# A change to a kernel

A Trainium2 kernel in Tile for eight cores. Each change is traced through the code before it is run; then its result is given, and at the end why.

## The inputs

From the reference program:

~~~python
kernel_name = 'mk_xattn_ffn_d1_seqx_r4_57e658'
~~~

The reference program's inputs, by name, type and shape, before any split over the cores:

~~~text
x: bfloat16 [4, 512, 256]
ctx_1024: bfloat16 [4, 1601, 256]
L0_xattn_Wq: bfloat16 [256, 256]
L0_xattn_bq: bfloat16 [256]
L0_xattn_Wk: bfloat16 [256, 256]
L0_xattn_bk: bfloat16 [256]
L0_xattn_Wv: bfloat16 [256, 256]
L0_xattn_bv: bfloat16 [256]
L0_xattn_Wo: bfloat16 [256, 256]
L0_xattn_bo: bfloat16 [256]
L0_ffn_gate_w: bfloat16 [8, 256]
L0_ffn_w_up: bfloat16 [8, 768, 256]
L0_ffn_w_down: bfloat16 [8, 256, 384]
L0_ffn_sg_gate: bfloat16 [384, 256]
L0_ffn_sg_up: bfloat16 [384, 256]
L0_ffn_sg_down: bfloat16 [256, 384]
~~~

## The kernel

This version passes the check below.

~~~python
from concourse import bass, mybir
from concourse.libnrt import PhysicalAddress
from concourse.masks import make_identity
from concourse.replica_groups import get_dma_mask_from_physical, logical_to_physical_core_id
F32 = mybir.dt.float32
BF = mybir.dt.bfloat16
I32 = mybir.dt.int32
ACTF = mybir.ActivationFunctionType
ALU = mybir.AluOpType
def input_shard_spec():
    b = ("core_a", "core_b")
    return {"x": (b, None, None), "ctx_1024": (b, None, None)}
def kernel(tc, ins, outs):
    nc = tc.nc
    out = outs[0]
    x_d = ins["x"]
    ctx_d = ins["ctx_1024"]
    import contextlib
    with contextlib.ExitStack() as st:
        cst = st.enter_context(tc.sbuf_pool(name="cst", bufs=1))
        wk = st.enter_context(tc.sbuf_pool(name="wk", bufs=2))
        hp = st.enter_context(tc.sbuf_pool(name="hp", bufs=3))
        po = st.enter_context(tc.psum_pool(name="po", bufs=1))
        pa = contextlib.ExitStack()
        ps = pa.enter_context(tc.psum_pool(name="ps", bufs=3))
        ET = mybir.EngineType
        startup = contextlib.ExitStack()
        startup.enter_context(tc.manual_schedule(engines={ET.Pool, ET.PE, ET.DVE, ET.Activation}))
        warm = cst.tile([128, 512], BF, name="warm")
        nc.vector.memset(warm[:], 0.0)
        par_v = nc.vector.snap(nc.vector.partition_id() & 1)
        xa = cst.tile([128, 2, 2, 256], BF, name="xa")
        xv = x_d[0].rearrange("(t p two) d -> p t two d", t=2, p=128, two=2)
        nc.sync.dma_start(out=xa[:, 0, :, :], in_=xv[:, 0, :, :])
        ctxT = cst.tile([128, 2, 512], BF, name="ctxT")
        wnat = {}
        def load_w(n, eng):
            t = cst.tile([128, 2, 256], BF, name="nat" + n)
            eng.dma_start(out=t[:], in_=ins["L0_xattn_" + n].rearrange("(c p) d -> p c d", p=128))
            wnat[n] = t
        load_w("Wk", nc.sync)
        load_w("Wq", nc.sync)
        load_w("Wv", nc.sync)
        nc.sync.dma_start_transpose(out=ctxT[:], in_=ctx_d[0, 0:512, :])
        nc.sync.dma_start(out=xa[:, 1, :, :], in_=xv[:, 1, :, :])
        bqkv = cst.tile([128, 3, 2], BF, name="bqkv")
        bo_bc = cst.tile([128, 256], BF, name="bo_bc")
        gate_n = cst.tile([128, 256], BF, name="gate_n")
        nc.gpsimd.memset(gate_n[:], 0.0)
        load_w("Wo", nc.sync)
        def load_b(i, n):
            nc.gpsimd.dma_start(out=bqkv[:, i, :], in_=ins["L0_xattn_" + n].rearrange("(c p) -> p c", p=128))
        acw = cst.tile([128, 1], F32, name="acw")
        nc.vector.memset(acw[:], 0.0)
        nc.scalar.activation(out=acw[:], in_=acw[:], func=ACTF.Exp)
        hm = cst.tile([128, 8], F32, name="hm")
        nc.gpsimd.memset(hm[:], 1.0)
        nc.gpsimd.affine_select(out=hm[:], in_=hm[:], compare_op=ALU.is_ge, fill=0.0, base=0,
                                pattern=[[-16, 8]], channel_multiplier=1)
        nc.gpsimd.affine_select(out=hm[:], in_=hm[:], compare_op=ALU.is_ge, fill=0.0, base=15,
                                pattern=[[16, 8]], channel_multiplier=-1)
        hm2 = cst.tile([128, 2], F32, name="hm2")
        nc.vector.reduce_sum(out=hm2[:], in_=hm[:].rearrange("p (q r) -> p r q", r=2), axis=mybir.AxisListType.X)
        hmB = cst.tile([128, 2, 128], F32, name="hmB")
        nc.vector.tensor_scalar(out=hmB[:], in0=hm2[:].unsqueeze(2).to_broadcast([128, 2, 128]), scalar1=0.25, scalar2=None, op0=ALU.mult)
        ident = cst.tile([128, 128], BF, name="ident")
        make_identity(nc, ident[:])
        mhalf = cst.tile([128, 2], F32, name="mhalf")
        nc.gpsimd.memset(mhalf[:], -0.5)
        load_b(0, "bk")
        load_b(1, "bq")
        M01 = cst.tile([128, 2, 64], BF, name="M01")
        nc.gpsimd.memset(M01[:], 1.0)
        nc.gpsimd.affine_select(out=M01[:], in_=M01[:], compare_op=ALU.is_ge, fill=0.0, base=0,
                                pattern=[[1, 2], [2, 64]], channel_multiplier=-1)
        PT = [cst.tile([128, 16, 256], BF, name="PT0"), cst.tile([128, 16, 512], BF, name="PT1")]
        V1 = cst.tile([128, 4, 16, 17], BF, name="V1")
        nc.vector.memset(V1[:, :, :, 16:17], 1.0)
        wg, wu, wd = [], [], []
        guT = cst.tile([128, 2, 384], BF, name="sgT")
        uuT = cst.tile([128, 2, 384], BF, name="suT")
        ddT = cst.tile([128, 3, 256], BF, name="sdT")
        nc.sync.dma_start_transpose(out=guT[:], in_=ins["L0_ffn_sg_gate"][:, :])
        nc.sync.dma_start_transpose(out=uuT[:], in_=ins["L0_ffn_sg_up"][:, :])
        nc.sync.dma_start_transpose(out=ddT[:], in_=ins["L0_ffn_sg_down"][:, :])
        wg.append(guT[:, :, :]); wu.append(uuT[:, :, :]); wd.append(ddT[:, :, :])
        upv = ins["L0_ffn_w_up"].rearrange("e r d -> (e r) d")
        dnv = ins["L0_ffn_w_down"].rearrange("e r d -> (e r) d")
        for e, ups, n in ((0, (4,), 4), (4, (2,), 2), (6, (1, 1), 2)):
            dnT = cst.tile([128, 3, 256 * n], BF, name=f"dnT{e}")
            for m in ups:
                upT = cst.tile([128, 2, 768 * m], BF, name=f"upT{len(wg)}")
                nc.sync.dma_start_transpose(out=upT[:], in_=upv[(len(wg) - 1) * 768:(len(wg) - 1 + m) * 768, :])
                for k in range(m):
                    wg.append(upT[:, :, k * 768:k * 768 + 384])
                    wu.append(upT[:, :, k * 768 + 384:k * 768 + 768])
            nc.sync.dma_start_transpose(out=dnT[:], in_=dnv[e * 256:(e + n) * 256, :])
            for k in range(n):
                wd.append(dnT[:, :, k * 256:(k + 1) * 256])
        def layernorm(src, dst, tag, src2=None):
            mv = wk.tile([128, 2], F32, name="mv", tag="mv" + tag)
            st6 = wk.tile([128, 6], F32, name="st", tag="st" + tag)
            nc.vector.bn_stats(out=st6[:], in_=src)
            yield
            nc.vector.bn_aggr(out=mv[:], in_=st6[:])
            yield
            ve = wk.tile([128, 1], F32, name="ve", tag="ve" + tag)
            nc.vector.tensor_scalar(out=ve[:], in0=mv[:, 1:2], scalar1=1e-5, scalar2=None, op0=ALU.add)
            rstd = wk.tile([128, 1], F32, name="rstd", tag="rs" + tag)
            nc.gpsimd.tensor_tensor(out=rstd[:], in0=ve[:], in1=mhalf[:, 0:1], op=ALU.pow)
            yield
            nc.vector.tensor_scalar(out=dst, in0=src if src2 is None else src2, scalar1=mv[:, 0:1], scalar2=rstd[:],
                                    op0=ALU.subtract, op1=ALU.mult)
            yield
        pw = ps.tile([128, 512], F32, name="pw", tag="s")
        def fill(n):
            for _ in range(n):
                nc.tensor.matmul(pw[:], warm[:, 0:128], warm[:], start=True, stop=True)
        WT = {}
        def wtrans(n, eng):
            p = ps.tile([128, 2, 256], BF, name="ptr", tag="s")
            for c in range(2):
                for o in range(2):
                    nc.tensor.transpose(p[:, c, o * 128:(o + 1) * 128], wnat[n][:, o, c * 128:(c + 1) * 128], ident[:])
            t = cst.tile([128, 2, 256], BF, name="T" + n)
            if eng is nc.scalar:
                nc.scalar.copy(out=t[:], in_=p[:])
            else:
                nc.vector.tensor_copy(out=t[:], in_=p[:])
            WT[n] = t
        KT = cst.tile([128, 2, 512], BF, name="KT")
        QTm = cst.tile([128, 2, 2, 2, 128], BF, name="QTm")
        b32 = cst.tile([128, 2, 2], F32, name="b32")
        def kproj(o):
            p = ps.tile([128, 512], F32, name="pk", tag="s")
            for c in range(2):
                nc.tensor.matmul(p[:], WT["Wk"][:, c, o * 128:(o + 1) * 128], ctxT[:, c, :], start=c == 0, stop=c == 1)
            nc.scalar.activation(out=KT[:, o, :], in_=p[:], func=ACTF.Identity, bias=b32[:, 0, o:o + 1])
        v_t = {}
        def vevac(kt2, eng):
            (eng.copy if eng is nc.scalar else eng.tensor_copy)(
                out=V1[:, 2 * kt2:2 * kt2 + 2, :, 0:16], in_=v_t[kt2][:].rearrange("p k (h d) -> p k h d", h=16))
        def vproj(kt2):
            p = po.tile([128, 2, 256], F32, name="pv", tag="m")
            for k in range(2):
                kt = kt2 * 2 + k
                for c in range(2):
                    nc.tensor.matmul(p[:, k, :], ctxT[:, c, kt * 128:(kt + 1) * 128], WT["Wv"][:, c, :], start=c == 0, stop=c == 1)
            v_t[kt2] = p
        xn = cst.tile([128, 2, 256], BF, name="xn")
        xnT = cst.tile([128, 2, 2, 128], BF, name="xnT")
        xsel = [xa[:, t, bass.ds(par_v, 1), :][:, 0, :] for t in range(2)]
        pq = [None, None]
        px = [None, None]
        def xtrans(t):
            px[t] = (po if t else ps).tile([128, 2, 128], BF, name="pxt", tag="oy" if t else "s")
            for c in range(2):
                nc.tensor.transpose(px[t][:, c, :], xn[:, t, c * 128:(c + 1) * 128], ident[:])
        def xcopy(t):
            nc.vector.tensor_copy(out=xnT[:, t, :, :], in_=px[t][:])
        def qproj(t):
            pq[t] = po.tile([128, 2, 128], F32, name="pq", tag="oy")
            for o in range(2):
                for c in range(2):
                    nc.tensor.matmul(pq[t][:, o, :], WT["Wq"][:, c, o * 128:(o + 1) * 128], xnT[:, t, c, :], start=c == 0, stop=c == 1)
        def qm(t, o):
            nc.vector.scalar_tensor_tensor(out=QTm[:, t, o, :, :], in0=pq[t][:, o, None, :].to_broadcast([128, 2, 128]),
                                           scalar=b32[:, 1, o:o + 1], in1=hmB[:], op0=ALU.add, op1=ALU.mult)
        for n in (1, 1, 1, 1, 1):
            fill(n)
            pw = ps.tile([128, 512], F32, name="pw", tag="s")
        ln0 = layernorm(xsel[0], xn[:, 0, :], "a0")
        ln1 = layernorm(xsel[1], xn[:, 1, :], "a1")
        next(ln0)
        next(ln0)
        next(ln0)
        load_b(2, "bv")
        for P in PT:
            nc.gpsimd.memset(P[:, :, 0:64].bitcast(F32), 0.0)
        wtrans("Wk", nc.vector)
        next(ln0)
        M = cst.tile([128, 64], BF, name="M")
        nc.vector.tensor_copy(out=M[:], in_=M01[:, bass.ds(par_v, 1), :])
        wtrans("Wq", nc.scalar)
        wtrans("Wv", nc.scalar)
        nc.scalar.dma_start(out=bo_bc[:], in_=ins["L0_xattn_bo"][None, :].to_broadcast([128, 256]))
        xtrans(0)
        xcopy(0)
        nc.vector.tensor_copy(out=b32[:], in_=bqkv[:, 0:2, :])
        next(ln1)
        next(ln1)
        kproj(0)
        qproj(0)
        kproj(1)
        nc.scalar.dma_start(out=gate_n[0:8, :], in_=ins["L0_ffn_gate_w"][:, :])
        par_p = nc.gpsimd.snap(nc.gpsimd.partition_id() & 1)
        xs = cst.tile([128, 2, 256], BF, name="xs")
        for t in range(2):
            nc.gpsimd.tensor_copy(out=xs[:, t, :], in_=xa[:, t, bass.ds(par_p, 1), :][:, 0, :])
        next(ln1)
        qm(0, 0)
        bvT = cst.tile([128, 2, 128], BF, name="bvT")
        nc.gpsimd.tensor_copy(out=bvT[:], in_=bqkv[:, 2, :].unsqueeze(2).to_broadcast([128, 2, 128]))
        xb = cst.tile([128, 256], F32, name="xb")
        bob = cst.tile([128, 256], F32, name="bob")
        def bias(p, start):
            nc.tensor.matmul(p, ident[:], bo_bc[:], start=start, stop=False)
            for c in range(2):
                nc.tensor.matmul(p, bvT[:, c, :], WT["Wo"][:, c, :], start=False, stop=start and c == 1)
        def bias1():
            p = ps.tile([128, 2, 512], F32, name="pbob", tag="s")
            bias(p[:, 0, 0:256], True)
            for c in range(2):
                nc.tensor.matmul(p[:, 1, 8 * c:8 * c + 8], gate_n[:, c * 128:(c + 1) * 128], ident[:, 0:8], start=True, stop=True)
            return p
        def pre(t):
            p = po.tile([128, 256], F32, name="pwo", tag="m")
            if t == 0:
                nc.tensor.matmul(p[:], ident[:], xs[:, 0, :], start=True, stop=False)
                bias(p[:], False)
            return p
        pre_t = {}
        o_ps = [None, None]
        o_t = [None, None]
        s_t = {}
        def korder(t):
            return [1, 0] if t == 0 else [3, 2, 0, 1]
        HEADS1 = [8 * c + 4 * a + 2 * g + r for c in range(2) for a in range(2) for r in range(2) for g in range(2)]
        def heads(t, i):
            return slice(4 * i, 4 * i + 4) if t == 0 else slice(2 * i, 2 * i + 2)
        def scores(t, i):
            if (t, i) == (1, 7):
                s = [pf.tile([128, 512], F32, name="s", tag="gu", bufs=5) for g in range(2)]
            else:
                s = ps.tile([128, 2, 512], F32, name="s", tag="s")
                s_t[t, i] = s
                s = [s[:, g, :] for g in range(2)]
            s_t.setdefault((t, i), s)
            for n, kt in enumerate(korder(t)):
                lo = 64 if n == 0 else 0
                c0, c1 = max(0, 128 * n - 64), 128 * n + 64
                for g in range(2):
                    h = (4 * i + 2 * g) if t == 0 else HEADS1[2 * i + g]
                    c, q, r = h // 8, slice(h % 8 // 2 * 32, h % 8 // 2 * 32 + 32), h % 2
                    lhs = KT[q, c, kt * 128:(kt + 1) * 128]
                    if t == 0:
                        nc.tensor.matmul(s[g][:, 0:384].rearrange("p (h q) -> p h q", h=2)[:, :, c0:c1], lhs,
                                         QTm[q, 0, c, :, lo:128], start=True, stop=True)
                    else:
                        nc.tensor.matmul(s[g][:, c0:c1], lhs, QTm[q, 1, c, r, lo:128], start=True, stop=True)
        def soft(t, i):
            s = s_t.pop((t, i))
            P = PT[t][:, heads(t, i), :]
            if t == 0:
                nc.scalar.activation(out=P[:, :, 64:256].rearrange("p (g h) q -> p g h q", g=2),
                                     in_=s[:, :, 0:384].rearrange("p g (h q) -> p g h q", h=2), func=ACTF.Exp)
            elif i == 7:
                for g in range(2):
                    nc.scalar.activation(out=P[:, g, 64:512], in_=s[g][:, 0:448], func=ACTF.Exp)
            else:
                nc.scalar.activation(out=P[:, :, 64:512], in_=s[:, :, 0:448], func=ACTF.Exp)
        def mask(t, i, eng=nc.vector):
            P = PT[t][:, heads(t, i), :]
            D = P[:, :, 64:192].rearrange("p h (b q) -> p h b q", b=2)
            eng.tensor_tensor(out=D, in0=D, in1=M[:, None, None, :].to_broadcast([128, 4 - 2 * t, 2, 64]),
                                                          op=ALU.mult)
        def pv(t, i):
            ko = korder(t)
            for j in range(16)[heads(t, i)]:
                h = HEADS1[j] if t else j
                for n, kt in enumerate(ko):
                    nc.tensor.matmul(o_ps[t][:, h, :], PT[t][:, j, 128 * n:128 * n + 128], V1[:, kt, h, :],
                                     start=n == 0, stop=n == len(ko) - 1)
        x1 = [cst.tile([128, 256], F32, name=f"x1_{t}") for t in range(2)]
        xT = [cst.tile([128, 2, 128], BF, name=f"xT{t}") for t in range(2)]
        yacc = [cst.tile([128, 256], F32, name=f"yacc{t}") for t in range(2)]
        comb = [cst.tile([128, 8], F32, name=f"comb{t}") for t in range(2)]
        gT = cst.tile([128, 2, 8], BF, name="gT")
        safe = cst.tile([128, 2], BF, name="safe")
        def check(t):
            ge = wk.tile([128, 16], F32, name="ge", tag="ge")
            nc.vector.tensor_scalar(out=ge[:], in0=rsum[t][:], scalar1=1e-25, scalar2=None, op0=ALU.is_ge)
            nc.vector.scalar_tensor_tensor(out=ge[:], in0=rsum[t][:], scalar=1e25, in1=ge[:], op0=ALU.is_le, op1=ALU.mult,
                                           accum_out=safe[:, t:t + 1])
        rsum = [None, None]
        def post(t, On=None):
            fast = On is None
            if fast:
                o = o_ps[t]
                r = wk.tile([128, 16], F32, name="r", tag=f"r{t}")
                nc.vector.reciprocal(out=r[:], in_=o[:, :, 16])
                yield "r"
                On = wk.tile([128, 16, 16], BF, name="On", tag=f"On{t}")
                nc.vector.tensor_tensor(out=On[:], in0=o[:, :, 0:16], in1=r[:].unsqueeze(2).to_broadcast([128, 16, 16]), op=ALU.mult)
                rsum[t] = r
                yield "On"
                p = o_t[t][:, 288:416].bitcast(BF).rearrange("p (c q) -> p c q", c=2)
            else:
                p = po.tile([128, 2, 128], BF, name="pOT", tag="oy")[:]
            Of = On[:].rearrange("p h d -> p (h d)")
            for c in range(2):
                nc.tensor.transpose(p[:, c, :], Of[:, c * 128:(c + 1) * 128], ident[:])
            OT = wk.tile([128, 2, 128], BF, name="OT", tag=f"OT{t}")
            copy = nc.scalar.copy if t and fast else nc.vector.tensor_copy
            copy(out=OT[:], in_=p)
            yield "OT"
            p = pre_t.pop(t, None) or pre(t)
            for c in range(2):
                nc.tensor.matmul(p[:], OT[:, c, :], WT["Wo"][:, c, :], start=t == 1 and c == 0, stop=c == 1)
            if t == 1:
                nc.vector.tensor_tensor(out=x1[t][:], in0=p[:], in1=xb[:], op=ALU.add)
            yield "x1"
            x2 = wk.tile([128, 256], BF, name="x2", tag=f"x2_{t}")
            ln = layernorm(x1[t][:] if t else p[:], x2[:], f"b{t}", x1[t][:])
            next(ln)
            yield "bn"
            next(ln)
            yield "aggr"
            next(ln)
            yield "ve"
            if t == 0:
                nc.vector.tensor_copy(out=x1[t][:], in_=p[:])
            yield "xc"
            next(ln)
            yield "x2"
            p = po.tile([128, 2, 128], BF, name="px2", tag="m")
            for c in range(2):
                nc.tensor.transpose(p[:, c, :], x2[:, c * 128:(c + 1) * 128], ident[:])
            yield "px2"
            copy(out=xT[t][:], in_=p[:])
            yield "xT"
            p = po.tile([128, 8], F32, name="plg", tag="m")
            for c in range(2):
                nc.tensor.matmul(p[:], xT[t][:, c, :], gT[:, c, :], start=c == 0, stop=c == 1)
            yield "lg"
            mx = wk.tile([128, 8], F32, name="mx", tag=f"mx{t}")
            nc.vector.max(out=mx[:], in_=p[:])
            yield "mx"
            hb = wk.tile([128, 1], F32, name="hb", tag=f"hb{t}")
            nc.vector.tensor_scalar(out=hb[:], in0=mx[:, 0:1], scalar1=mx[:, 1:2], scalar2=-0.5, op0=ALU.add, op1=ALU.mult)
            yield "max"
            top = wk.tile([128, 8], F32, name="top", tag=f"top{t}")
            nc.vector.tensor_scalar(out=top[:], in0=p[:], scalar1=mx[:, 1:2], scalar2=0.5, op0=ALU.is_ge, op1=ALU.mult)
            th = wk.tile([128, 8], F32, name="gth", tag=f"gth{t}")
            nc.scalar.activation(out=th[:], in_=p[:], func=ACTF.Tanh, bias=hb[:])
            yield "th"
            nc.vector.scalar_tensor_tensor(out=comb[t][:], in0=th[:], scalar=1.0, in1=top[:], op0=ALU.add, op1=ALU.mult)
            yield "comb"
        y_all = [cst.tile([128, 256], BF, name=f"y_all{t}") for t in range(2)]
        y_ps = {}
        h_t = {}
        g_t = {}
        LAST = (1, 8)
        TANH = ((0, 0), (0, 1))
        def parts(t, e):
            return ((0, 2), (2, 3)) if (t, e) == LAST else ((0, 3),)
        def gu(t, e):
            g_t[t, e] = []
            for lo, hi in parts(t, e):
                ss = [pf.tile([128, 512], F32, name="ff", tag="gu", bufs=5) for b in range(2)]
                for b, w in enumerate((wg[e], wu[e])):
                    for h in range(lo, hi):
                        for c in range(2):
                            nc.tensor.matmul(ss[b][:, (h - lo) * 128:(h - lo + 1) * 128], w[:, c, h * 128:(h + 1) * 128], xT[t][:, c, :],
                                             start=c == 0, stop=c == 1)
                g_t[t, e].append(ss)
        def silu(t, e):
            for k, (lo, hi) in enumerate(parts(t, e)):
                g, u = g_t[t, e][k]
                n = (hi - lo) * 128
                if (t, e) in TANH:
                    sg = hp.tile([128, 384], F32, name="th", tag="th", bufs=2)
                    nc.scalar.activation(out=sg[:], in_=g[:, 0:384], func=ACTF.Tanh, scale=0.5)
                    sg = sg, g
                else:
                    sg = hp.tile([128, 384], BF, name="sg", tag="sg")
                    nc.scalar.activation(out=sg[:, 0:n], in_=g[:, 0:n], func=ACTF.Silu)
                g_t[t, e][k] = sg, u
        def tanh_gate(t, e):
            ((th, g), u), = g_t[t, e]
            gp = hp.tile([128, 384], F32, name="gp", tag="gp", bufs=2)
            nc.vector.scalar_tensor_tensor(out=gp[:], in0=th[:], scalar=1.0, in1=g[:, 0:384], op0=ALU.add, op1=ALU.mult)
            g_t[t, e] = [(gp, u)]
        def glu(t, e):
            if (t, e) in TANH and isinstance(g_t[t, e][0][0], tuple):
                tanh_gate(t, e)
            h_t[t, e] = []
            for (lo, hi), (sg, u) in zip(parts(t, e), g_t.pop((t, e))):
                n = (hi - lo) * 128
                hh = hp.tile([128, 384], BF, name="hh", tag="hh")
                if (t, e) in TANH:
                    nc.vector.scalar_tensor_tensor(out=hh[:], in0=sg[:], scalar=0.5, in1=u[:, 0:384], op0=ALU.mult, op1=ALU.mult)
                else:
                    nc.vector.tensor_tensor(out=hh[:, 0:n], in0=u[:, 0:n], in1=sg[:, 0:n], op=ALU.mult)
                h_t[t, e] += [hh[:, k * 128:(k + 1) * 128] for k in range(hi - lo)]
        def down(t, e):
            if t == 1 and e >= 7:
                y = pf.tile([128, 256], F32, name="y", tag="gu", bufs=5)
            elif (t, e) == (0, 1):
                y = po.tile([128, 256], F32, name="y", tag="m")
            else:
                y = pf.tile([128, 256], F32, name="y", tag="y") if (e + t) % 2 == 0 else po.tile([128, 256], F32, name="y", tag="oy")
            hh = h_t.pop((t, e))
            for h in range(3):
                nc.tensor.matmul(y[:], hh[h], wd[e][:, h, :], start=h == 0, stop=h == 2)
            y_ps[t, e] = y
        def accum_pool(t, e):
            ys = hp.tile([128, 256], F32, name="ys", tag="ys", bufs=5)
            nc.scalar.activation(out=ys[:], in_=y_ps.pop((t, e))[:], func=ACTF.Copy, scale=comb[t][:, e - 1:e])
            nc.gpsimd.tensor_tensor(out=yacc[t][:] if e < 8 else y_all[t][:], in0=yacc[t][:], in1=ys[:], op=ALU.add)
        def accum(t, e):
            sc = 1.0 if e == 0 else comb[t][:, e - 1:e]
            nc.vector.scalar_tensor_tensor(out=yacc[t][:] if e < 8 else y_all[t][:], in0=y_ps.pop((t, e))[:], scalar=sc,
                                           in1=x1[t][:] if e == 0 else yacc[t][:], op0=ALU.mult, op1=ALU.add)
        ones = cst.tile([128, 2], BF, name="ones")
        nc.gpsimd.memset(ones[:], 1.0)
        all_safe = cst.tile([128, 8, 2], BF, name="all_safe")
        def share(dst, src):
            with tc.collective(replica_groups=[list(range(8))], shared_outs=[dst], sems=1) as cc:
                (recv,) = cc.sems
                inc = cc.remote_dma_broadcast_einops(dst, src, remote_sem=recv, repeat="R p f -> S p R f")
                cc.wait_inc(recv, inc, acquire=[dst])
        def send_to_0(t, every):
            pairs = [range(r, r + 2) for r in range(0, 8, 2)]
            with tc.collective(replica_groups=[list(range(8))], shared_outs=[every[:]], sems=4) as cc:
                for arm in tc.SwitchCoreId([ET.Pool]):
                    rank = arm.logical % 8
                    phys = [logical_to_physical_core_id(arm.logical - rank + r, arm.node_id_4) for r in range(8)]
                    masks = [get_dma_mask_from_physical(p, phys[0]) for p in phys]
                    to = PhysicalAddress.from_phys(phys[0], node_id=arm.node_id_4)
                    cc.remote_dma(every[:, rank, :], y_all[t][:], remote_sem=cc.sems[rank // 2], pid=to.pnc,
                                  routing_id=to.rid, dma_engine_mask=masks[rank])
                    if rank == 0:
                        for g, rs in enumerate(pairs):
                            cc.wait_inc(cc.sems[g], sum(masks[r].bit_count() for r in rs), acquire=[every[:, rs.start:rs.stop]])
            for rs in (pairs[0], pairs[2], pairs[1], pairs[3]):
                ov = out[rs.start // 2:rs.stop // 2, 256 * t:256 * t + 256, :].rearrange("b (p two) d -> p b (two d)", two=2)
                nc.sync.dma_start(out=ov, in_=every[:, rs.start:rs.stop, :].rearrange("p (b two) d -> p b (two d)", two=2))
        def send(t, name, parts=1):
            n = 128 // parts
            for q in range(parts):
                every = cst.tile([128, 8, 256], BF, name=f"{name}_{q}")
                rows = slice(q * n, q * n + n)
                share(every[rows], y_all[t][rows])
                ov = out[:, 256 * t + 2 * n * q:256 * t + 2 * n * (q + 1), :].rearrange("b (p two) d -> p b (two d)", two=2)
                nc.sync.dma_start(out=ov, in_=every[rows].rearrange("p (b two) d -> p b (two d)", two=2))
        def count_safe():
            p = po.tile([1, 16], F32, name="pcnt", tag="m")
            nc.tensor.matmul(p[:], ones[:, 0:1], all_safe[:].rearrange("p r t -> p (r t)"), start=True, stop=True)
            n_safe = cst.tile([1, 1], I32, name="n_safe")
            with nc.allow_low_precision("counts"):
                nc.vector.reduce_sum(out=n_safe[:], in_=p[:], axis=mybir.AxisListType.X)
            return n_safe
        def exact_attention(t):
            nk = 256 * (t + 1)
            am = cst.tile([128, 2, 512], F32, name="am")
            nc.gpsimd.memset(am[:], 0.0)
            nc.gpsimd.affine_select(out=am[:], in_=am[:], compare_op=ALU.is_ge, fill=-3e38, base=256 * t,
                                    pattern=[[1, 2], [-1, 512]], channel_multiplier=2)
            On = wk.tile([128, 16, 16], BF, name="On", tag=f"On{t}")
            for h in range(16):
                c, q, r = h // 8, slice(h % 8 // 2 * 32, h % 8 // 2 * 32 + 32), h % 2
                p = pf.tile([128, 512], F32, name="es", tag="gu", bufs=5)
                nc.tensor.matmul(p[:, 0:nk], QTm[q, t, c, r, :], KT[q, c, 0:nk], start=True, stop=True)
                sm = wk.tile([128, 512], F32, name="sm_", tag="esm")
                nc.vector.tensor_tensor(out=sm[:, 0:nk], in0=p[:, 0:nk], in1=am[:, bass.ds(par_v, 1), 0:nk][:, 0, :], op=ALU.add)
                mx = wk.tile([128, 2], F32, name="emx", tag="emx")
                nc.vector.reduce_max(out=mx[:, 0:1], in_=sm[:, 0:nk], axis=mybir.AxisListType.X)
                nc.vector.tensor_scalar(out=mx[:, 1:2], in0=mx[:, 0:1], scalar1=-1.0, scalar2=None, op0=ALU.mult)
                P = wk.tile([128, 512], BF, name="eP", tag="eP")
                rs = wk.tile([128, 2], F32, name="ers", tag="ers")
                nc.scalar.activation(out=P[:, 0:nk], in_=sm[:, 0:nk], func=ACTF.Exp, bias=mx[:, 1:2], accum_out=rs[:, 0:1])
                p = pf.tile([128, 512], BF, name="ept", tag="gu", bufs=5)
                for kt in range(nk // 128):
                    nc.tensor.transpose(p[:, kt * 128:(kt + 1) * 128], P[:, kt * 128:(kt + 1) * 128], ident[:])
                eT = wk.tile([128, 512], BF, name="eT", tag="eT")
                nc.vector.tensor_copy(out=eT[:, 0:nk], in_=p[:, 0:nk])
                p = pf.tile([128, 16], F32, name="eo", tag="gu", bufs=5)
                for kt in range(nk // 128):
                    nc.tensor.matmul(p[:], eT[:, kt * 128:(kt + 1) * 128], V1[:, kt, h, 0:16], start=kt == 0, stop=kt == nk // 128 - 1)
                nc.vector.reciprocal(out=rs[:, 1:2], in_=rs[:, 0:1])
                nc.vector.tensor_scalar(out=On[:, h, :], in0=p[:], scalar1=rs[:, 1:2], scalar2=None, op0=ALU.mult)
            return On
        def fallback(n_ok):
            with tc.If(n_ok < 8 * 4096, preferred_fallthrough_block=False):
                for t in range(2):
                    for _ in post(t, exact_attention(t)):
                        pass
                    for e in range(9):
                        gu(t, e)
                        silu(t, e)
                        glu(t, e)
                        down(t, e)
                        accum(t, e)
                    if t == 0:
                        send(0, "every_again")
        def upto(g, *names):
            for name in names:
                while next(g) != name:
                    pass
        units = [(t, e) for t in range(2) for e in range(9)]
        U = len(units)
        posts = [post(0), post(1)]
        def open_o(t):
            o_t[t] = po.tile([128, 512], F32, name=f"o{t}", tag="oy")
            o_ps[t] = o_t[t][:, 0:272].rearrange("p (h d) -> p h d", h=16)
        def warm_o(t, n):
            for _ in range(n):
                nc.tensor.matmul(o_t[t][:, 416:512], warm[:, 0:128], warm[:, 0:96], start=True, stop=True)
        vproj(0)
        scores(0, 0)
        scores(0, 1)
        soft(0, 0)
        qm(0, 1)
        next(ln1)
        vevac(0, nc.vector)
        wtrans("Wo", nc.vector)
        xtrans(1)
        xcopy(1)
        scores(0, 2)
        soft(0, 1)
        qproj(1)
        scores(0, 3)
        vproj(1)
        soft(0, 2)
        mask(0, 0, nc.gpsimd)
        mask(0, 1, nc.gpsimd)
        qm(1, 0)
        qm(1, 1)
        mask(0, 2)
        soft(0, 3)
        scores(1, 0)
        soft(1, 0)
        mask(0, 3)
        vevac(1, nc.vector)
        open_o(0)
        pv(0, 0)
        scores(1, 1)
        soft(1, 1)
        pv(0, 2)
        pv(0, 1)
        pv(0, 3)
        scores(1, 2)
        soft(1, 2)
        pre_t[0] = pre(0)
        upto(posts[0], "On")
        mask(1, 0)
        upto(posts[0], "OT")
        scores(1, 3)
        soft(1, 3)
        scores(1, 4)
        soft(1, 4)
        mask(1, 1)
        upto(posts[0], "x1")
        open_o(1)
        pv(1, 0)
        warm_o(1, 6)
        pv(1, 1)
        upto(posts[0], "ve")
        mask(1, 2)
        scores(1, 5)
        soft(1, 5)
        pb = bias1()
        upto(posts[0], "xc")
        pv(1, 2)
        scores(1, 6)
        soft(1, 6)
        mask(1, 3)
        upto(posts[0], "x2")
        upto(posts[0], "px2")
        nc.vector.tensor_copy(out=gT[:].rearrange("p c e -> p (c e)"), in_=pb[:, 1, 0:16])
        nc.vector.tensor_copy(out=bob[:], in_=pb[:, 0, 0:256])
        pa.close()
        pf = st.enter_context(tc.psum_pool(name="pf", bufs=1, reuse_waits="tile"))
        pv(1, 3)
        scores(1, 7)
        soft(1, 7)
        upto(posts[0], "xT")
        mask(1, 4)
        gu(0, 0)
        silu(0, 0)
        pv(1, 4)
        mask(1, 5, nc.gpsimd)
        upto(posts[0], "lg")
        mask(1, 6, nc.gpsimd)
        upto(posts[0], "mx")
        tanh_gate(0, 0)
        upto(posts[0], "max")
        glu(0, 0)
        gu(0, 1)
        silu(0, 1)
        upto(posts[0], "th")
        pv(1, 5)
        gu(0, 2)
        silu(0, 2)
        pv(1, 6)
        tanh_gate(0, 1)
        glu(0, 1)
        upto(posts[0], "comb")
        mask(1, 7, nc.gpsimd)
        nc.gpsimd.tensor_tensor(out=xb[:], in0=xs[:, 1, :], in1=bob[:], op=ALU.add)
        plan = ("On", "OT", "x1", "ve", "x2", "xT", "lg", "max", "comb")
        ahead = {n: n + 3 if n < 10 else n + 2 for n in range(U - 2) if n != 10}
        for n in range(U):
            if 0 < n < U - 1:
                glu(*units[n + 1])
            down(*units[n])
            if n == 0:
                accum(*units[0])
            if n == 0:
                pv(1, 7)
            if n < len(plan) and plan[n]:
                upto(posts[1], plan[n])
            if n in ahead:
                gu(*units[ahead[n]])
            if n:
                (accum_pool if n <= 8 else accum)(*units[n])
            if n in ahead:
                silu(*units[ahead[n]])
            if n == 2:
                check(0)
            if n == 6:
                check(1)
            if n == 9:
                share(all_safe[:], safe[:])
            if n == 9:
                send(0, "every0")
                every1 = cst.tile([128, 8, 256], BF, name="every1")
                nc.gpsimd.memset(every1[:], 0.0)
            if n == 13:
                n_safe = count_safe()
            if n == U - 3:
                n_ok = nc.values_load(n_safe[0:1, 0:1], engines=[ET.PE, ET.DVE, ET.Activation, ET.Pool, ET.SP], min_val=0, max_val=8 * 4096)
        fallback(n_ok)
        st.enter_context(startup)
        send_to_0(1, every1)
~~~

## The check

Each version is built for the chip and then run in the instruction-level simulator with its race detector on. The run must end, and the outputs must be finite and agree with the reference within bounds. A version can fail by a data race, a semaphore race, a deadlock, NaN or inf, wrong values, a read of memory that it has not written, or a refusal by the build. The simulator fills memory that was never written with NaN and refuses most reads of bytes that still belong to an earlier tile. Tile gives a tile its slot at its first write; tiles of one tag take their slots in the order in which the code first writes them, while other ready work may be reordered; a deadlock over slots is found when the kernel is built. The race detector takes semaphore waits and drains, with what follows from them, as order. Queue order serves between TensorE's matmuls and transposes, except in the row-tile case below; on another engine it does not order a compute instruction's write after an earlier compute instruction's read, whatever the distance. It also counts as data races, when nothing orders them, two engines on one PSUM bank and 32-partition quadrant, reads included; two matmuls from different row tiles of one tiling mode into one bank and quadrant; and two Pool instructions in which different Q7 cores both read or both write the same 16 partitions, the cores being counted from each operand's start partition. A wait on an engine's compute instruction covers its earlier compute instructions. Most reads of SBUF or PSUM bytes last written under another tensor's name are refused, padding included.

## Change 1, to the kernel above

~~~diff
--- before.py
+++ after.py
@@ -104,10 +104,8 @@
             yield
             nc.vector.bn_aggr(out=mv[:], in_=st6[:])
             yield
-            ve = wk.tile([128, 1], F32, name="ve", tag="ve" + tag)
-            nc.vector.tensor_scalar(out=ve[:], in0=mv[:, 1:2], scalar1=1e-5, scalar2=None, op0=ALU.add)
             rstd = wk.tile([128, 1], F32, name="rstd", tag="rs" + tag)
-            nc.gpsimd.tensor_tensor(out=rstd[:], in0=ve[:], in1=mhalf[:, 0:1], op=ALU.pow)
+            nc.gpsimd.scalar_tensor_tensor(out=rstd[:], in0=mv[:, 1:2], scalar=1e-5, in1=mhalf[:, 0:1], op0=ALU.add, op1=ALU.pow)
             yield
             nc.vector.tensor_scalar(out=dst, in0=src if src2 is None else src2, scalar1=mv[:, 0:1], scalar2=rstd[:],
                                     op0=ALU.subtract, op1=ALU.mult)
~~~

### Trace

1. The diff has one hunk, inside `layernorm`. It removes the `wk` tile `ve` (tag `"ve" + tag`, [128,1] F32) and the DVE `tensor_scalar` that filled it with variance + 1e-5. The Pool `tensor_tensor` with `pow` becomes a Pool `scalar_tensor_tensor`. That instruction reads `mv[:, 1:2]`, the immediate 1e-5 and `mhalf[:, 0:1]`, and writes `rstd`. No PSUM bank, explicit semaphore or collective is touched.

2. Is any use of the tile `ve` left behind? The other occurrences are `yield "ve"`, the `upto(posts[0], "ve")` call and the `plan` entry, all generator labels. The number of bare `yield`s in `layernorm` stays at four: after `bn_stats`, after `bn_aggr`, after `rstd`, and after the final `tensor_scalar`. For ln0, three `next(ln0)` calls still reach the `rstd` yield and the fourth writes `xn[:, 0, :]`. In `post`, "bn", "aggr", "ve" and "x2" still match one `next(ln)` each. No StopIteration appears.

3. Are the new operand's bytes written first? `nc.vector.bn_aggr(out=mv[:], in_=st6[:])` writes both columns of `mv`, mean and variance, under the same name. Pool now reads column 1 directly after it. `nc.gpsimd.memset(mhalf[:], -0.5)` fills `mhalf` early on the same Pool queue, well before `next(ln0)` runs. Consecutive Pool instructions are not a barrier between Q7 cores, but both operands start at partition 0, so core k reads the 16 partitions that it wrote.

4. Is DVE to Pool ordered for `mv`? Formerly Pool waited on the `ve` write; now it needs the tick of `bn_aggr`. Both are tile accesses that Tile tracks, so the semaphore comes from the read of `mv`. The last DVE instruction reads `mv[:, 0:1]` and `rstd[:]`, and the Pool write of `rstd` is tracked likewise. After `bn_aggr`, Pool and DVE only read `mv`, which conflicts with nothing.

5. Slot reuse: tag `mv` + tag has two buffers per layernorm tag. Tags a0 and a1 are each used once. b0 and b1 are each used once in the main path and once more in `fallback`, making two in total and fitting `bufs=2`. The release of `mv` now also depends on a Pool reader, but no third allocation waits for it. Removing the `ve` tags only frees SBUF.

6. Can the manual schedule deadlock? `startup` fixes the orders of Pool, PE, DVE and Activation. For ln0 the chain is `bn_aggr` on DVE, the fused operation on Pool, then the normalising `tensor_scalar` on DVE. Each producer precedes its consumer in code order. One DVE instruction disappears, and no backward edge is added.

7. Values: `scalar_tensor_tensor` computes (in0 op0 scalar) op1 in1, as `accum` uses it with mult then add. That gives (var + 1e-5) ** -0.5 in F32, the same expression as before. Variance is non-negative, so the base is positive and no NaN follows.

8. Is the instruction legal on its engine? Every operand is in SBUF, F32, [128,1], at a multiple of 4 bytes, and none is in PSUM. The opcode remains. In the printed code each `scalar_tensor_tensor` is issued on `nc.vector`: `qm`, `check`, `post`, `tanh_gate`, `glu`, `accum`. On Pool stand `tensor_tensor`, `tensor_copy`, `memset`, `affine_select` and DMAs. The Trainium skill, in its GPSIMD reference, describes a `TENSOR_TENSOR` path and lists `memset` and `tensor_copy` among the common operations. Its Vector engine page treats `scalar_tensor_tensor` as a Vector instruction. It does not say whether Pool accepts that opcode, so this place does not close.

9. The printed code gives a hint about it. The kernel ran the add on DVE and kept a whole tile `mhalf` of -0.5 so that Pool's power could be a plain `tensor_tensor`. A two-operation scalar instruction on Pool would have needed neither. That shape fits an engine limited to `tensor_tensor` for arithmetic, though it could equally be a choice of speed.

10. Weighing: ordering, slots, yields and arithmetic all close. The riskiest new access, Pool's read of `mv[:, 1:2]`, is covered by the tracked `bn_aggr` write. The one open question is whether the build accepts `scalar_tensor_tensor` on Pool. If it does not, refusal comes before anything runs and on every schedule. The forecast leans to a build refusal, with passing as the only serious alternative.

Verdict before the run: the build refuses it (chance of passing: 40 in 100).

### Result

The version was refused by the build.

~~~text
ValueError: I-200: Engine Pool is invalid for TensorScalarPtr instruction. Must be DVE. A scalar_tensor_tensor runs only on the Vector engine (DVE), and the compiler refuses the program. Use nc.vector.scalar_tensor_tensor
~~~

## Trying a fix

Step 8 located this fault and left it open: I-200 refuses the TensorScalarPtr instruction on engine Pool, which is the `rstd` line of `layernorm`. The repair must keep add and `pow` fused on DVE. Every other printed `scalar_tensor_tensor` is already on `nc.vector`.

~~~diff
--- before.py
+++ after.py
@@ -106,5 +106,5 @@
             yield
             rstd = wk.tile([128, 1], F32, name="rstd", tag="rs" + tag)
-            nc.gpsimd.scalar_tensor_tensor(out=rstd[:], in0=mv[:, 1:2], scalar=1e-5, in1=mhalf[:, 0:1], op0=ALU.add, op1=ALU.pow)
+            nc.vector.scalar_tensor_tensor(out=rstd[:], in0=mv[:, 1:2], scalar=1e-5, in1=mhalf[:, 0:1], op0=ALU.add, op1=ALU.pow)
             yield
             nc.vector.tensor_scalar(out=dst, in0=src if src2 is None else src2, scalar1=mv[:, 0:1], scalar2=rstd[:],
~~~

DVE is the engine that the message demands, and Tile tracks `mv` and `rstd` between its instructions. The new cross-engine edge is from Pool's memset of `mhalf`, which stands before `ln0` and waits for nothing later on DVE, so no cycle forms. The yields and the slots stay as traced. The remaining risk is `pow` on DVE, which no printed line uses there; it weighs little against the message's own advice. Chance of passing: 88 in 100.

The patched version stopped with an error in the simulator.

~~~text
concourse.bass_interp.WorkerFailure: Worker process crashed during simulation: 1 (exit code 1), 2 (exit code 1), 3 (exit code 1), 4 (exit code 1), 5 (exit code 1), 6 (exit code 1), 7 (exit code 1), 8 (exit code 1)
Worker 1 raised NotImplementedError: DVE TensorScalarPtr wait:S[Pool_88]>=7 out=[dt.float32@rstd_199_set:[[1, 128], [1, 1]]] in=[dt.float32@mv_195_set+1:[[2, 128], [1, 1]], 0.00001, dt.float32@mhalf_148_set:[[2, 128], [1, 1]]] op0=AluOpType.add reverse0=False op1=AluOpType.pow reverse1=False apply_transpose=False is_tensor_scalar_addr=False is_scalar_tensor_tensor=True is_tensor_tensor_scan=False negate_second_output=False  update:S[DVE_88]++1 layer=timed_kernel: pow has no VectorE implementation on trn2 (neuron-cc rejects it); use GpSimd
(The other workers' errors are in this exception's `raised`, and on stderr.)
~~~

### A second try, on top of the first

The run shows that the I-200 refusal is gone, while the first try's choice of engine exposed another fault: the DVE TensorScalarPtr instruction with op0 add and op1 `pow` stops because `pow` has no VectorE implementation on trn2. The message shows the `rstd` line of `layernorm`, reading `mv` at column 1, 0.00001 and `mhalf`. Pool has `pow` but not `scalar_tensor_tensor`, and DVE the reverse, so neither engine runs this instruction. This repair is to leave the power on Pool and still spare the `ve` tile and the DVE add. The original `rstd` line already ran `pow` as a Pool `tensor_tensor`, and `accum_pool` runs an add so. Column 1 of `mhalf` is never read and can hold 1e-5, with `rstd` taking the sum.

~~~diff
--- before.py
+++ after.py
@@ -67,5 +67,6 @@
         make_identity(nc, ident[:])
         mhalf = cst.tile([128, 2], F32, name="mhalf")
-        nc.gpsimd.memset(mhalf[:], -0.5)
+        nc.gpsimd.memset(mhalf[:, 0:1], -0.5)
+        nc.gpsimd.memset(mhalf[:, 1:2], 1e-5)
         load_b(0, "bk")
         load_b(1, "bq")
@@ -106,5 +107,6 @@
             yield
             rstd = wk.tile([128, 1], F32, name="rstd", tag="rs" + tag)
-            nc.vector.scalar_tensor_tensor(out=rstd[:], in0=mv[:, 1:2], scalar=1e-5, in1=mhalf[:, 0:1], op0=ALU.add, op1=ALU.pow)
+            nc.gpsimd.tensor_tensor(out=rstd[:], in0=mv[:, 1:2], in1=mhalf[:, 1:2], op=ALU.add)
+            nc.gpsimd.tensor_tensor(out=rstd[:], in0=rstd[:], in1=mhalf[:, 0:1], op=ALU.pow)
             yield
             nc.vector.tensor_scalar(out=dst, in0=src if src2 is None else src2, scalar1=mv[:, 0:1], scalar2=rstd[:],
~~~

Both operations are Pool `tensor_tensor` forms that the passing kernel uses, and the arithmetic is unchanged. The two memsets write separate columns before any use. The in-place power reads and writes `rstd` from partition 0 in both instructions, so each Q7 core keeps its own partitions, and Tile orders the dependency. The yields, slots and space stay as they were. A small risk is the extra Pool instruction per `layernorm` in the manual schedule, but its producer precedes it, so no cycle arises. Chance of passing: 93 in 100.

The patched version passed the check.

The run confirms that Pool takes an add and a `pow` as `tensor_tensor`; the patched version was not run on a chip. The first try's "must keep add and `pow` fused on DVE" is false: `pow` is not implemented there. The patch cures the fault for the check. It keeps the `ve` tile and the DVE add out, but gives up the single fused instruction. The split of the `mhalf` memset was not tested alone.

## Why change 1 failed

The rule that decides the case comes from the first message: this two-operation form belongs to DVE alone. The second message adds the other half: the power itself has no implementation on trn2's VectorE and belongs on GpSimd. Before the change the split protected these lines, with the add as `tensor_scalar` on DVE and the power as `tensor_tensor` on Pool. The operands are not what the build refused.

On a chip. The build refuses this version, so no program exists and nothing reaches a chip.

The trace in hindsight. The forecast was right, and for the real cause. Step 8 decided it by leaving Pool's acceptance open, and step 10 made that the likeliest failure. Step 9 was a guess from the code's shape. The refused instruction still reads `mhalf`, so the refusal does not test "A two-operation scalar instruction on Pool would have needed neither". The runs do not show that Pool is "limited to `tensor_tensor` for arithmetic" either: the patched version uses only that form for the two operations and tries no `tensor_scalar` there. What the second message does explain is why the power stood on Pool at all. Steps 3 to 7, on order, slots and values, were not put to a run for this version, which the build refused first.

To carry over. When a change fuses operations or moves one to another engine, check that this very instruction, with each of its operations, is allowed on that engine: Pool took `tensor_tensor` with add and with `pow` here but not `scalar_tensor_tensor`, and DVE takes `scalar_tensor_tensor` but not with `pow`.
